# Reordering the last three steps of the second FFN/attention stream across PE, VectorE and the Pool queue

A Trainium2 kernel in raw Bass, reviewed for correctness before it was run.

## The reference

~~~python
import numpy as np
import jax
import jax.numpy as jnp
def _softmax(x, axis=-1):
    return jax.nn.softmax(x, axis=axis)
def _gelu(x):
    return jax.nn.gelu(x, approximate=True)
def _silu(x):
    return jax.nn.silu(x)
def _sigmoid(x):
    return jax.nn.sigmoid(x)
def _layernorm(x, axis=-1, eps=1e-05):
    m = jnp.mean(x, axis=axis, keepdims=True)
    v = jnp.var(x, axis=axis, keepdims=True)
    return (x - m) / jnp.sqrt(v + eps)
def _scatter_add(tgt, idx, src, axis=0):
    return tgt.at[idx].add(src)
def _segment_sum(src, seg, n):
    return jax.ops.segment_sum(src, seg, n)
kernel_name = 'mk_macaron_d1_jaxref_r8_043eac'
def setup_inputs(seed: int=0):
    np.random.seed(seed)
    _w = jnp.asarray
    def _L0_attn_setup():
        import jax, jax.numpy as jnp
        import numpy as np
        from jax import lax
        N_EMBD = 128
        N_HEAD = 16
        HEAD_DIM = N_EMBD // N_HEAD
        EPS = 1e-06
        B, T = (4, 256)
        def _feature_map(x):
            return jax.nn.elu(x) + 1.0
        key = jax.random.key(seed)
        ks = jax.random.split(key, 5)
        scale = 1.0 / np.sqrt(N_EMBD)
        return {'x': jax.random.normal(ks[0], (B, T, N_EMBD), jnp.float32), 'W_attn': jax.random.normal(ks[1], (N_EMBD, 3 * N_EMBD), jnp.float32) * scale, 'b_attn': jax.random.normal(ks[2], (3 * N_EMBD,), jnp.float32) * 0.01, 'W_proj': jax.random.normal(ks[3], (N_EMBD, N_EMBD), jnp.float32) * scale, 'b_proj': jax.random.normal(ks[4], (N_EMBD,), jnp.float32) * 0.01}
    _L0_attn_in = _L0_attn_setup()
    def _L0_ffn_setup():
        import jax, jax.numpy as jnp
        import numpy as np
        B, S = (4, 64)
        H = 128
        I = 352
        E = 8
        K = 2
        IS = 176
        key = jax.random.key(seed)
        ks = jax.random.split(key, 8)
        def init(k, shape, fan_in):
            return (jax.random.normal(k, shape, jnp.float32) / np.sqrt(fan_in)).astype(jnp.float32)
        return {'hidden_states': jax.random.normal(ks[0], (B, S, H), jnp.float32), 'gate_w': init(ks[1], (H, E), H), 'Wg': init(ks[2], (E, H, I), H), 'Wu': init(ks[3], (E, H, I), H), 'Wd': init(ks[4], (E, I, H), I), 'Sg': init(ks[5], (H, IS), H), 'Su': init(ks[6], (H, IS), H), 'Sd': init(ks[7], (IS, H), IS)}
    _L0_ffn_in = _L0_ffn_setup()
    _d = {'L0_attn_x': _L0_attn_in['x'], 'L0_attn_W_attn': _L0_attn_in['W_attn'], 'L0_attn_b_attn': _L0_attn_in['b_attn'], 'L0_attn_W_proj': _L0_attn_in['W_proj'], 'L0_attn_b_proj': _L0_attn_in['b_proj'], 'L0_ffn_gate_w': _L0_ffn_in['gate_w'], 'L0_ffn_Wg': _L0_ffn_in['Wg'], 'L0_ffn_Wu': _L0_ffn_in['Wu'], 'L0_ffn_Wd': _L0_ffn_in['Wd'], 'L0_ffn_Sg': _L0_ffn_in['Sg'], 'L0_ffn_Su': _L0_ffn_in['Su'], 'L0_ffn_Sd': _L0_ffn_in['Sd']}
    _x0 = _d['L0_attn_x']
    _d['L0_attn_x'] = jax.random.normal(jax.random.fold_in(jax.random.key(seed), 1), (32, 256, 128), dtype=_x0.dtype)
    del _x0
    return _d
def reference(L0_attn_x, L0_attn_W_attn, L0_attn_b_attn, L0_attn_W_proj, L0_attn_b_proj, L0_ffn_gate_w, L0_ffn_Wg, L0_ffn_Wu, L0_ffn_Wd, L0_ffn_Sg, L0_ffn_Su, L0_ffn_Sd):
    def _L0_attn_ref(x, W_attn, b_attn, W_proj, b_proj):
        import jax, jax.numpy as jnp
        import numpy as np
        from jax import lax
        N_EMBD = 128
        N_HEAD = 16
        HEAD_DIM = N_EMBD // N_HEAD
        EPS = 1e-06
        B, T = (4, 256)
        def _feature_map(x):
            return jax.nn.elu(x) + 1.0
        Bb, Tt, C = x.shape
        qkv = x @ W_attn + b_attn
        q, k, v = jnp.split(qkv, 3, axis=-1)
        def to_heads(t):
            return t.reshape(Bb, Tt, N_HEAD, HEAD_DIM).transpose(1, 0, 2, 3)
        q = _feature_map(to_heads(q))
        k = _feature_map(to_heads(k))
        v = to_heads(v)
        def step(carry, inp):
            kv, ksum = carry
            qt, kt, vt = inp
            kv = kv + kt[..., :, None] * vt[..., None, :]
            ksum = ksum + kt
            num = jnp.einsum('bhi,bhij->bhj', qt, kv)
            den = jnp.einsum('bhi,bhi->bh', qt, ksum)[..., None] + EPS
            return ((kv, ksum), num / den)
        init = (jnp.zeros((Bb, N_HEAD, HEAD_DIM, HEAD_DIM), x.dtype), jnp.zeros((Bb, N_HEAD, HEAD_DIM), x.dtype))
        _, y = lax.scan(step, init, (q, k, v))
        y = y.transpose(1, 0, 2, 3).reshape(Bb, Tt, C)
        return y @ W_proj + b_proj
    def _L0_ffn_ref(hidden_states, gate_w, Wg, Wu, Wd, Sg, Su, Sd):
        import jax, jax.numpy as jnp
        import numpy as np
        B, S = (4, 64)
        H = 128
        I = 352
        E = 8
        K = 2
        IS = 176
        b, s, h = hidden_states.shape
        x = hidden_states.reshape(-1, h)
        T = x.shape[0]
        logits = x @ gate_w
        top_v, top_i = jax.lax.top_k(logits, K)
        top_p = jax.nn.softmax(top_v, axis=-1)
        combine = jnp.zeros((T, E), x.dtype).at[jnp.arange(T)[:, None], top_i].add(top_p)
        g = jnp.einsum('th,ehi->tei', x, Wg)
        u = jnp.einsum('th,ehi->tei', x, Wu)
        d = jnp.einsum('tei,eih->teh', jax.nn.silu(g) * u, Wd)
        expert_out = jnp.einsum('te,teh->th', combine, d)
        shared = jax.nn.silu(x @ Sg) * (x @ Su) @ Sd
        return (expert_out + shared).reshape(b, s, h)
    x = L0_attn_x
    x = x + 0.5 * _L0_ffn_ref(_layernorm(x, axis=-1), L0_ffn_gate_w, L0_ffn_Wg, L0_ffn_Wu, L0_ffn_Wd, L0_ffn_Sg, L0_ffn_Su, L0_ffn_Sd)
    x = x + _L0_attn_ref(_layernorm(x, axis=-1), L0_attn_W_attn, L0_attn_b_attn, L0_attn_W_proj, L0_attn_b_proj)
    x = x + 0.5 * _L0_ffn_ref(_layernorm(x, axis=-1), L0_ffn_gate_w, L0_ffn_Wg, L0_ffn_Wu, L0_ffn_Wd, L0_ffn_Sg, L0_ffn_Su, L0_ffn_Sd)
    return x
_drawn_inputs = setup_inputs
def setup_inputs(seed=0):
    import zlib
    import numpy as np
    out = dict(_drawn_inputs(seed))
    spreads = {}
    factors = {'L0_attn_b_attn': 3.526, 'L0_attn_b_proj': 3.795}
    for name, (base, spread) in spreads.items():
        noise = np.random.default_rng([zlib.crc32(name.encode()), seed]).standard_normal(out[name].shape)
        drawn = base * np.exp(spread * noise) if base else spread * noise
        out[name] = jnp.asarray(drawn.astype(out[name].dtype))
    for name, factor in factors.items():
        out[name] = (out[name] * factor).astype(out[name].dtype)
    return out
~~~

## The kernel before

This version passed the check below.

Parts that the change does not touch are left out, as marked.

~~~python
import math
from contextlib import ExitStack
import concourse.bass as bass
from concourse import mybir
F32, F16, I32, U32 = mybir.dt.float32, mybir.dt.float16, mybir.dt.int32, mybir.dt.uint32
ALU = mybir.AluOpType
ACT = mybir.ActivationFunctionType
AX = mybir.AxisListType
P = 128
D = 128
E = 8
K = 2
FI = 352
FS = 176
B, S = 32, 256
T = B * S
TILE = P
NJ = 4
GT = NJ * TILE
NG = T // GT
HEADS, HD = 16, 8
BLK = 256
HALVES = BLK // P
NBLK = T * K // BLK + E
NC = 3
FP = NC * P
SC = 2
UNITS = SC
SW = FS // SC
REGION = T + BLK
ROWS = E * REGION + E * BLK
WORDS = 130
NOTOK = float(1 << 20)
SX, SWT, SH, SBIAS = 10, 8, 2, 10
SF = SX
ONE_ROW = 32
KAPPA = 1.0 / 0.3755206739412637 ** 2
R1, R2 = -3.3344031124410334, 4.997372853377801
EPS_LN, EPS_DEN = 1e-5, 1e-6
VD = HD + 1
KW = HEADS * HD
KVW = KW * VD
PHASES = 5
LAST = 4
MERGED = 12
COMPLETE = 10
XE = 4
ROWS_AHEAD = 4
def macaron(nc, x, w_attn, b_attn, w_proj, b_proj, gate_w, wg, wu, wd, sg, su, sd, out):
    ctx = ExitStack()
    with ctx:
        def sb(name, shape, dt=F32):
            return ctx.enter_context(nc.sbuf_tensor(name, shape, dt))
        def ps(name, shape, dt=F32):
            return ctx.enter_context(nc.psum_tensor(name, shape, dt))
        def sem(name):
            return ctx.enter_context(nc.semaphore(name))
        routed = nc.dram_tensor("routed_rows", (ROWS, WORDS), F32).ap()
        result = nc.dram_tensor("expert_results", (K * T, D), F32).ap()
        X = sb("X", [P, T // P * D])
        PR = sb("PR", [P, NG * NJ * K])
        WGU = sb("WGU", [P, 2, 2 * E * FP], F16)
        WG, WU = WGU[:, :, 0:E * FP], WGU[:, :, E * FP:2 * E * FP]
        WD = sb("WD", [P, 2, E * NC * D], F16)
        GW = sb("GW", [P, 2, E], F16)
        SGW = sb("SGW", [P, 2, FS], F16)
        SUW = sb("SUW", [P, 2, FS], F16)
        SDW = sb("SDW", [SW, SC * D])
        AW = sb("AW", [P, 3 * D])
        PW = sb("PW", [P, D])
        WSIZE = E * NC * D
# ... lines 72 to 146 left out
        YL = [reused("p (j k d) -> p j k d", j=NJ, k=K, d=D) for u in range(LAST)]
# ... lines 148 to 160 left out
        PSUM = ps("PSUM", [P, 8 * 512])
        def bank(n, m=1):
            return PSUM[:, 512 * n:512 * (n + m)]
        PT = bank(0).bitcast(F16)
        PL = bank(1)
        PG = [bank(3), bank(4)]
        PS = [[(bank(2), bank(4)), (bank(3), bank(5))], [(bank(3), bank(4)), (bank(3), bank(4))]]
        PQKV = bank(3, 2).rearrange("p (a c) -> p a c", a=2)
        PT32 = bank(0)
        TOTAL = PL[:, 112:112 + VD * HEADS + P]
        CARRY = PL[:, 112:112 + VD * HEADS]
        PXN = bank(7).rearrange("p (j d) -> p j d", j=NJ)
        POS = [bank(6), bank(2)]
        PKV = bank(5, 3)[:, 3 * 512 - KVW:3 * 512]
        PE_T = bank(7).bitcast(F16)
        PE_Y = bank(6)
        PTAB = bank(7)
        SUM_BEFORE, SUM_ALL, SUM_UPTO = PTAB[:, 0:P], PTAB[:, P:P + 1], PTAB[:, P + 8:P + 9]
        SUM_OFFSET, SUM_EXPERT = PTAB[:, 256:256 + NBLK], PTAB[:, 384:384 + NBLK]
# ... lines 180 to 392 left out
        def _(pool):
# ... lines 394 to 397 left out
            pool.memset(rows_p[:, :], 0.0)
            pool.memset(ones32[:, :], 1.0)
            pool.memset(ident[:, :], 0.0)
            pool.memset(ident32[:, :], 0.0)
# ... lines 402 to 418 left out
            pool.affine_select(out=before[:, :], in_=ones16[:, :], compare_op=ALU.is_gt, fill=0.0, base=0,
                               pattern=[[1, P]], channel_multiplier=-1)
            pool.affine_select(out=upto[:, :], in_=ones32[:, :], compare_op=ALU.is_ge, fill=0.0, base=0,
                               pattern=[[1, P]], channel_multiplier=-1)
            pool.affine_select(out=is_row[:, :], in_=is_row[:, :], compare_op=ALU.not_equal, fill=1.0, base=0,
                               pattern=[[-1, 2]], channel_multiplier=1)
            heads = same_head[:, 0:VD * HEADS].rearrange("p (v h) -> p v h", v=VD)
            pool.affine_select(out=heads, in_=heads, compare_op=ALU.is_ge, fill=0.0, base=0,
                               pattern=[[0, VD], [-HD, HEADS]], channel_multiplier=1)
            pool.drain()
            pool.affine_select(out=heads, in_=heads, compare_op=ALU.is_ge, fill=0.0, base=HD - 1,
                               pattern=[[0, VD], [HD, HEADS]], channel_multiplier=-1)
            pool.iota(expert_no[:, :, :], [[0, NJ], [1, E]], base=0, channel_multiplier=0,
                      allow_small_or_imprecise_dtypes=True)
            pool.iota(block_no[:, :], [[1, NBLK]], base=0, channel_multiplier=0,
                      allow_small_or_imprecise_dtypes=True)
            pool.iota(region0[:, :], [[REGION, E]], base=0, channel_multiplier=0,
                      allow_small_or_imprecise_dtypes=True)
            pool.iota(block_row[:, :], [[BLK, NBLK]], base=0, channel_multiplier=0,
                      allow_small_or_imprecise_dtypes=True)
            for v in range(ROWS_AHEAD):
                pool.iota(row[v][:, :, WORDS - 2], [[K, NJ]], base=(v if v < 3 else v - ROWS_AHEAD) * K * GT, channel_multiplier=K * NJ,
                          allow_small_or_imprecise_dtypes=True)
            pool.drain().then_inc(s_constants, 1)
            def scatter(n, u, ks=range(K)):
                if 0 in ks:
                    pool.wait_ge(s_placed_rows, n + 1)
                    pool.wait_ge(s_row_words, n + 1)
                    if not isinstance(n, int) or n >= NG:
                        pool.tensor_tensor(ticket[:, u:u + 1], ones32[:, 0:1], ones32[:, 0:1], ALU.mult).then_inc(s_ticket, 1)
                for k in ks:
                    for j in range(NJ):
                        pool.indirect_dma_start(routed, bass.IndirectOffsetOnAxis(ap=idx[u][:, k, j:j + 1], axis=0),
                                                row[u][:, j, :], None).then_inc(s_scattered[u], 16)
            def results(n, u):
                if isinstance(n, int) and n in (NBLK - 1, 2 * NBLK - 1):
                    pool.drain().then_inc(s_carrier, 1)
                    return
                pool.wait_ge(s_block_results, n + 1)
                pool.tensor_tensor(carrier[:, u:u + 1], ones32[:, 0:1], ones32[:, 0:1], ALU.mult).then_inc(s_carrier, 1)
                for h in range(HALVES):
                    pool.indirect_dma_start(result, bass.IndirectOffsetOnAxis(ap=eidx[u][:, h:h + 1], axis=0),
                                            ey[u][:, h, :], None, bounds_check=K * T - 1, oob_is_err=False
                                            ).then_inc(s_results[u], 16)
            def outer(m, q, a):
                pool.wait_ge(s_features, m * 2 + (q + 1))
                k4 = qk[:, q, a, D:2 * D].rearrange("p (j h i) -> p j h i", j=1, h=HEADS).to_broadcast([P, HD, HEADS, HD])
                v4 = val[:, q, a, 1:VD, :].rearrange("p j (h i) -> p j h i", i=1).to_broadcast([P, HD, HEADS, HD])
                pool.tensor_tensor(kv[:, q, a, :].rearrange("p (j h i) -> p j h i", j=HD, h=HEADS), k4, v4, ALU.mult
                                   ).then_inc(s_outer, 1)
            def combine(g):
                pool.wait_ge(s_weighed, g - (MERGED - 1))
                for k in range(K):
                    pool.tensor_tensor(X3(g), X3(g), YL[g % LAST][:, :, k, :], ALU.add)
                    last = pool.drain()
                last.then_inc(s_combined, 1)
            def row_low(n, u):
                pool.wait_ge(s_norm_high, n + 1)
                pool.tensor_tensor(row[u][:, :, D // 2:D].bitcast(F16), xn[:, 0, :, :],
                                   row[u][:, :, 0:D // 2].bitcast(F16), ALU.subtract).then_inc(s_norm_low, 1)
            for f in range(2):
                ffn[0] = f
                if f == 0:
                    for n in range(NG):
                        scatter(n, n % ROWS_AHEAD)
                else:
                    def step(m, u, route, attend, ready, settle):
                        if attend:
                            outer(m + 1, 1, 1)
                        split = isinstance(m, int) and m == NG - 1
                        if split:
                            scatter(m + (NG - 1), 1 - u, range(1))
                        if route:
                            row_low(m + NG, u)
                        if ready:
                            outer(m + 2, 0, 0)
                            outer(m + 2, 0, 1)
                            outer(m + 2, 1, 0)
                        for g in rest_of(m):
                            combine(g)
                        if settle:
                            scatter(m + (NG - 1), 1 - u, range(1, K) if split else range(K))
                    streams_of(pool, step)
                for v in range(ROWS_AHEAD):
                    pool.wait_ge(s_scattered[v], scattered(f, v))
                phase_end(pool, f + 1)
                pairs(pool, f * NBLK, (f + 1) * NBLK, results)
                if f:
                    for u in range(2):
                        pool.wait_ge(s_results[u], 16 * HALVES * (NBLK // 2 - u) * 2)
                    phase_end(pool, 3)
        @block.scalar
        def _(act):
            def part(dst, src):
                return act.activation(dst, src, ACT.Copy, scale=float(2 ** SWT))
            def expert_weights(w, b):
                if not isinstance(w, int):
                    for q in range(2):
                        act.wait_ge(s_expert_weights[q], 16)
                else:
                    act.wait_ge(s_expert_weights[2], 16 * NC)
                for dst, src in weight_parts(w, b):
# ... lines 521 to 528 left out
            def norm_first(g, v, known):
                act.wait_ge(s_deviations, known)
                wait(act, s_norm_low, g)
                normalize(PXN, v, g)
                act.drain()
            def high_first(g, v):
                wait(act, s_scattered[v], (g - v) * (16 * K * NJ // ROWS_AHEAD))
                act.activation(row[v][:, :, 0:D // 2].bitcast(F16), PXN, ACT.Copy).then_inc(s_norm_high, 1)
            def norm(n, u, g):
                act.wait_ge(s_deviations, g + (NG + 3))
                normalize(xn[:, 0, :, :], 0, g)
                act.drain()
            def high(n, u, g):
                act.wait_ge(s_scattered[u], (g - u) * (16 * K * NJ // 2) + 16 * K * NJ * NG // ROWS_AHEAD)
                act.activation(row[u][:, :, 0:D // 2].bitcast(F16), xn[:, 0, :, :], ACT.Copy).then_inc(s_norm_high, 1)
            def evacuate(n, u):
                act.wait_ge(s_norm_turned, n + 1)
# ... lines 546 to 553 left out
            def words(n, v, g, added=None):
                tanh(n)
                if added is not None:
                    act.wait_ge(s_projected, added + 1)
                act.activation(row[v][:, :, WORDS - 1], which[:, :, 0], ACT.Copy)
                if added is not None:
                    residual(added)
                if not isinstance(n, int) or n >= ROWS_AHEAD:
                    act.activation(row[v][:, :, WORDS - 2], row[v][:, :, WORDS - 2], ACT.Copy,
                                   bias=float((2 if ffn[0] else ROWS_AHEAD) * K * GT))
                act.drain()
                pr = PR[:, cols(g, NJ * K)].rearrange("p (j k) -> p j k", k=K)
                for k in range(K):
                    last = act.activation(pr[:, :, k], th[:, :], ACT.Copy, scale=0.5 - k, bias=0.5)
                last.then_inc(s_row_words, 1)
            def norm_attention(m):
                act.wait_ge(s_deviations, m + (NG + 1))
                normalize(xn[:, 1, :, :], 1, m).then_inc(s_attn_rows, 1)
            def norm_evacuate(m):
                act.wait_ge(s_attn_turned, m + 1)
# ... lines 574 to 640 left out
            def first_ffn(n, v, i=None, b=None):
# ... lines 642 to 664 left out
                elif n == 14:
                    attention_weights()
            def streams(m, u, route, attend, ready, settle):
                n = m + NG
                if settle:
# ... lines 670 to 717 left out
        def _(pe):
# ... lines 719 to 727 left out
            def transposes(n, u, m=None, ready=False):
                pe.wait_ge(s_norm_low, n + 1)
                if m is None:
                    wait(pe, s_xT, n)
# ... lines 732 to 736 left out
            def logits(n, u, carried=0):
                pe.wait_ge(s_xT, n + 1)
                wait(pe, s_placed_rows, n)
                wait(pe, s_carried, carried)
                for j in range(NJ):
# ... lines 742 to 761 left out
            def ups(n, u):
                wait(pe, s_shared_hidden, n * UNITS)
                for c in range(UNITS):
                    w = slice(c * SW, (c + 1) * SW)
                    product(PS[0][c][1][0:SW, :], [SUW[:, 0, w], SUW[:, 1, w]], [xT[u][:, a, :] for a in range(2)]
                            ).then_inc(s_shared_ups, 1)
            def positions(n):
                pe.wait_ge(s_chosen, n + 1)
                pos = PL[:, 64:64 + (NJ + 1) * E]
# ... lines 771 to 785 left out
            def block_sums(f):
# ... lines 787 to 790 left out
                pe.matmul(SUM_OFFSET, offset_turned[:, :], past[:, :], start=True, stop=True).then_inc(s_block_sums, 1)
            def down(n, u, m=None):
                pe.wait_ge(s_shared_hidden, n * UNITS + UNITS)
                if m is None:
# ... lines 795 to 835 left out
            def total_products(m, q):
                if q:
                    pe.wait_ge(s_placed_rows, m + (NG - 1))
                else:
                    wait(pe, s_carried, 2 * m)
# ... lines 841 to 843 left out
            def carry(m, q):
                pe.wait_ge(s_total, 2 * m + (q + 1))
                pe.matmul(CARRY, total[:, q, VD * HEADS:VD * HEADS + P], total[:, q, 0:VD * HEADS], start=True, stop=True).then_inc(s_carry, 1)
            def y_transposes(m, route):
                pe.wait_ge(s_y, m + 1)
                if route:
# ... lines 850 to 854 left out
                mm.then_inc(s_y_turned, 1)
            def project_tokens(m):
                if not isinstance(m, int) or m > 1:
                    pe.wait_ge(s_shared_added, m + (NG - 1))
# ... lines 859 to 881 left out
            def number(v):
                return pe.snap(numbers[v], min_val=0, max_val=E - 1)
            def block_gate_up(n, u, e, ahead=None, v=0):
                pe.wait_ge(s_block_T, n + 1)
                wait(pe, s_block_hidden, n - 1)
# ... lines 887 to 904 left out
            def experts(f):
                n0, n1 = f * NBLK, (f + 1) * NBLK
                PASS = 2 * XE
                def step(m, v, e, turn=True, down=True, read=True):
                    n, u, w = m + n0, v % 2, (v + 1) % XE
                    if turn:
# ... lines 911 to 919 left out
                step(0, 0, e, down=False)
                step(1, 1, e, down=False)
                with pe.Fori(0, (NBLK - 4) // PASS) as i:
                    e = [number(v) for v in range(XE)]
# ... lines 924 to 945 left out
            def first_ffn(n, v, i=None, b=None):
                u = v % 2
                edge = isinstance(n, int)
                positions(n)
                if not edge or 0 < n < NG - 1:
                    transposes(n + 1, (v + 1) % 4)
                gates(n, u)
                ups(n, u)
                if edge and n == 0:
                    transposes(1, 1)
                if not edge or n < NG - 1:
                    logits(n + 1, 1 - u)
                if edge and n == NG - 1:
                    fresh_sums(0)
                    block_sums(0)
                if not edge or n > 0:
                    down(n - 1, 1 - u)
                if not edge or 0 < n < NG - 1:
                    keep_warm(6)
            def streams(m, u, route, attend, ready, settle):
                n = m + NG
                if settle:
                    last = isinstance(m, int) and m >= NG - 1
                    if last:
                        pe.wait_ge(s_shared_hidden, (n - 1) * UNITS)
                    else:
                        pe.wait_ge(s_qkv_parts, (m + 1) * 2 + 2)
                        pe.wait_ge(s_features, (m + 1) * 2 + 2)
                    gate_up(n - 1, 1 - u, 0)
                    if isinstance(m, int) and m == NG:
                        fresh_sums(1)
                if attend:
                    running_sums(m + 1, 0, 1)
                if settle:
                    gate_up(n - 1, 1 - u, 1)
                if attend:
                    running_sums(m + 1, 1, 0)
                if ready and not (isinstance(m, int) and m == -2):
                    attention_transposes(m + 2)
                if attend:
                    total_products(m + 1, 1)
                if ready and not (isinstance(m, int) and m == -2):
                    for a in range(2):
                        qkv_products(m + 2, 0, a)
                if attend:
                    running_sums(m + 1, 1, 1)
                    carry(m + 1, 1)
                if route:
                    transposes(n, u, m, ready)
                if ready:
                    total_products(m + 2, 0)
                    for a in range(2):
                        qkv_products(m + 2, 1, a)
                if isinstance(m, int) and m == NG:
                    block_sums(1)
                if isinstance(m, int) and m == NG - 1:
                    logits(n, u)
                if settle:
                    if isinstance(m, int) and m == NG:
                        pe.wait_ge(s_shared_added, n - 1)
                        down(n - 1, 1 - u, m - 1)
                    else:
                        down(n - 1, 1 - u, m)
                if ready:
                    carry(m + 2, 0)
                    running_sums(m + 2, 0, 0)
                if route and attend:
                    logits(n, u, 2 * m + 5 if ready else 2 * m + 4)
                if attend:
                    y_transposes(m + 1, route)
                ahead = isinstance(m, int) and m == NG - 2
                if attend:
                    project_tokens(m + 1)
                if ahead:
                    positions(n)
                if attend:
                    project(m + 1)
                if route and not ahead:
                    positions(n)
            ffn[0] = 0
            transposes(0, 0)
            pe.wait_ge(s_gates_low, 1)
            logits(0, 0)
            groups(pe, first_ffn)
            down(NG - 1, 1)
            phase_end(pe, 1)
            experts(0)
            ffn[0] = 1
            pe.wait_ge(s_projection, 16 * HD)
            streams_of(pe, streams)
            phase_end(pe, 2)
            experts(1)
            phase_end(pe, 3)
        @block.vector
        def _(dve):
            def low(dst, src, high, scale):
                return dve.scalar_tensor_tensor(out=dst, in0=src, scalar=float(2 ** scale), in1=high,
                                                op0=ALU.mult, op1=ALU.subtract)
            def e3(ap, n):
                return ap.rearrange("p (e i) -> p e i", e=E)[:, :, 0:n]
# ... lines 1046 to 1060 left out
            def deviations(count, first=0, last=2):
                q = slice(first, last)
                v, y, a, h = var[:, q, :], rstd[:, q, :], newton[:, q, :], shift[:, q, :]
                dve.drain()
                dve.tensor_scalar(v, mv[:, q, :, 1], EPS_LN, KAPPA * 2.0 ** (-2 * SX), ALU.add, ALU.mult)
                dve.drain()
                dve.tensor_scalar(y.bitcast(I32), v.bitcast(I32), -0.5, float(0x5f3759df), ALU.mult, ALU.add)
                dve.drain()
                dve.tensor_tensor(a, y, y, ALU.mult)
                dve.drain()
                dve.tensor_tensor(a, a, v, ALU.mult)
                dve.drain()
                dve.scalar_tensor_tensor(out=h, in0=a, scalar=R1, in1=a, op0=ALU.add, op1=ALU.mult)
                dve.drain()
                dve.scalar_tensor_tensor(out=y, in0=h, scalar=R2, in1=y, op0=ALU.add, op1=ALU.mult)
                dve.drain()
                dve.tensor_tensor(a, y, y, ALU.mult)
                dve.drain()
                dve.scalar_tensor_tensor(out=a, in0=a, scalar=-0.5 / KAPPA, in1=v, op0=ALU.mult, op1=ALU.mult)
                dve.drain()
                dve.scalar_tensor_tensor(out=y, in0=a, scalar=1.5, in1=y, op0=ALU.add, op1=ALU.mult)
                dve.drain()
                dve.scalar_tensor_tensor(out=shift[:, q, :], in0=mv[:, q, :, 0], scalar=-1.0, in1=y, op0=ALU.mult,
                                         op1=ALU.mult).then_inc(s_deviations, count)
            def choose(n, u, g):
                wait(dve, s_row_words, n)
                dve.wait_ge(s_logits, n + 1)
                dve.tensor_reduce(lg[:, :, :], PL[:, 0:NJ * 2 * E].rearrange("p (j b e) -> p j e b", j=NJ, b=2), AX.X, ALU.add)
# ... lines 1089 to 1092 left out
                for j in range(NJ):
                    dve.max_index(which[:, j, :], top[:, j, :], lg[:, j, :])
                dve.tensor_tensor(margin[:, :], top[:, :, 0], top[:, :, 1], ALU.subtract).then_inc(s_margin, 1)
                dve.drain()
                dve.tensor_tensor(pick[:, :, :, :],
# ... lines 1098 to 1102 left out
            def place(n, u, g):
# ... lines 1104 to 1112 left out
                dve.drain()
                dve.tensor_reduce(idx[u][:, :, :], pk[:, :, :, :], AX.X, ALU.max).then_inc(s_placed_rows, 1)
            def shared(n, u, c):
                dve.wait_ge(s_shared_silu, n * UNITS + (c + 1))
# ... lines 1117 to 1119 left out
                dve.scalar_tensor_tensor(out=hidden[u][:, c, :], in0=PS[ffn[0]][c][1][0:SW, :], scalar=2.0 ** -(SX + SWT),
                                         in1=ssil[:, c, :], op0=ALU.mult, op1=ALU.mult).then_inc(s_shared_hidden, 1)
            def shared_add(n, g):
                dve.wait_ge(s_shared_out, n + 1)
                xg = X[:, cols(g, GT)]
                dve.scalar_tensor_tensor(out=xg, in0=POS[ffn[0]], scalar=0.5, in1=xg,
                                         op0=ALU.mult, op1=ALU.add).then_inc(s_shared_added, 1)
            def ends():
                dve.drain()
                dve.tensor_copy(base_i[:, :], counts[:, NG * E:(NG + 1) * E]).then_inc(s_row_ends, 1)
            def tables(f):
# ... lines 1131 to 1137 left out
                dve.drain()
                dve.tensor_tensor(fresh[:, :], nb[:, E:(NG + 1) * E], nb[:, 0:NG * E], ALU.subtract).then_inc(s_fresh, 1)
            def tables_sums(f):
                dve.wait_ge(s_fresh_turned, f + 1)
# ... lines 1142 to 1147 left out
                dve.tensor_scalar(past[:, :], block_no[:, :], last_block[:, 0:1], None, ALU.is_ge)
                dve.tensor_tensor(offset_step[:, :], offset[:, 1:NG * E + 1], offset[:, 0:NG * E], ALU.subtract).then_inc(s_offsets, 1)
            def tables_rows(f):
                dve.wait_ge(s_offsets_turned, f + 1)
# ... lines 1152 to 1160 left out
            def block_mult(n, u):
                dve.wait_ge(s_block_silu, n + 1)
                at = 1536 * u + NC * BLK
                dve.scalar_tensor_tensor(out=eh32[u][:, :], in0=PSUM[:, at:at + NC * BLK], scalar=2.0 ** (SH - SX - SWT),
                                         in1=esil[u][:, :], op0=ALU.mult, op1=ALU.mult).then_inc(s_block_hidden, 1)
            def block_copy(n, v):
                dve.wait_ge(s_block_turned, n + 1)
# ... lines 1168 to 1175 left out
            def experts(f):
                n0, n1 = f * NBLK, (f + 1) * NBLK
                def step(n, v, ahead=True, merge=None):
                    u = v % 2
                    block_low(n - 1, 1 - u)
# ... lines 1181 to 1203 left out
                for b in range(XE):
                    step(n0 + (LAST + MERGED) * XE + 2 + b, (2 + b) % XE, ahead=b < XE - 1, merge=(MERGED, 0, b) if f else None)
                    if f == 0 and b == 0:
                        moments(1, 0)
                    if f == 0 and b == 1:
                        deviations(1, 1, 2)
                step(n1 - 2, 2, ahead=False)
                block_low(n1 - 2, 0)
                dve.drain().then_inc(s_block_T, 1)
# ... lines 1213 to 1215 left out
            def combine_part(f, g, u, j, k):
# ... lines 1217 to 1219 left out
                last = dve.scalar_tensor_tensor(out=x1, in0=YL[u][:, j, k, :], scalar=PR[:, cols(g, NJ * K, j * K + k, 1)],
                                                in1=x1, op0=ALU.mult, op1=ALU.add)
                if j == NJ - 1 and k == K - 1:
                    last.then_inc(s_combined, 1)
# ... lines 1224 to 1232 left out
            def multiply(m, q, a):
# ... lines 1234 to 1236 left out
                pr = prod[:, a, 0:KVW + a * VD * HEADS].rearrange("p (v h i) -> p v h i", v=VD, h=HEADS)
                dve.tensor_tensor(pr[:, :, :, 0:HD], PKV[:, :].rearrange("p (v h i) -> p v h i", v=VD, h=HEADS), q3, ALU.mult
                                  ).then_inc(s_sums_read, 1)
            def reduce(m, q, a):
                if a:
                    dve.wait_ge(s_carried, 2 * m + (q + 1))
                dve.tensor_reduce(num[:, 2 * q + a, :, :], prod[:, a, 0:KVW + a * VD * HEADS].rearrange("p (v h i) -> p v h i", v=VD, h=HEADS), AX.X, ALU.add)
            def attend(m, q, a):
                multiply(m, q, a)
                dve.drain()
                reduce(m, q, a)
            def mask_total(m, q):
                dve.wait_ge(s_total_products, 2 * m + (q + 1))
                dve.tensor_tensor(total[:, q, :], TOTAL, same_head[:, :], ALU.mult
                                  ).then_inc(s_total, 1)
            def divide(m):
                dve.drain()
                dve.tensor_scalar(rden[:, :, :], num[:, :, 0, :], EPS_DEN * 4.0 ** SF, None, ALU.add)
                dve.drain()
                dve.reciprocal(rden[:, :, :], rden[:, :, :])
                dve.drain()
                dve.tensor_tensor(y32[:, :, :].rearrange("p j (i h) -> p j i h", h=HEADS), num[:, :, 1:VD, :],
                                  rden[:, :, :].rearrange("p j (i h) -> p j i h", i=1).to_broadcast([P, NJ, HD, HEADS]),
                                  ALU.mult).then_inc(s_y, 1)
            dve.wait_ge(s_first_tokens, 32)
            def row_low(n, u):
                dve.wait_ge(s_norm_high, n + 1)
                dve.tensor_tensor(row[u][:, :, D // 2:D].bitcast(F16), PXN,
                                  row[u][:, :, 0:D // 2].bitcast(F16), ALU.subtract).then_inc(s_norm_low, 1)
            def attention_weights():
                dve.wait_ge(s_weights_high, 13)
                low(bias_l[:, :], bias_f[:, :], bias[:, :], SBIAS)
                dve.drain()
                dve.tensor_scalar(bias_l[:, :], bias_l[:, :], is_row[:, 1:2], None, ALU.mult)
                dve.drain()
                dve.scalar_tensor_tensor(out=bias[:, :], in0=bias[:, :], scalar=is_row[:, 0:1], in1=bias_l[:, :],
                                         op0=ALU.mult, op1=ALU.add)
                dve.drain()
                dve.memset(bias[ONE_ROW:ONE_ROW + 1, 0:2 * D], 2.0 ** SBIAS)
                dve.memset(rows_a[ONE_ROW:ONE_ROW + 1, :], 2.0 ** (SF - SBIAS))
            def first_ffn(n, v, i=None, b=None):
                u = v % 2
                edge = isinstance(n, int)
                if edge and n == 0:
                    place(0, 0, 0)
                    deviations(3, 1, 4)
                if edge and n == NG - 1:
                    ends()
# ... lines 1285 to 1293 left out
                if edge and n == 0:
                    row_low(1, 1)
                    dve.wait_ge(s_tokens, 16 * (NG - 4))
                    moments(0, 4)
                if not edge or n < NG - 1:
                    choose(n + 1, (v + 1) % 4, n + 1)
                if edge and n == 0:
                    place(1, 1, 1)
                    moments(1, 5)
                if not edge or n < NG - 2:
                    row_low(n + 2, (v + 2) % 4)
                if not edge or 0 < n < NG - 1:
                    place(n + 1, (v + 1) % 4, n + 1)
                if not edge or n > 0:
                    shared_add(n - 1, n - 1)
                if edge and n == 1:
                    deviations(1, 3, 4)
# ... lines 1311 to 1328 left out
                o += n
            last.then_inc(s_gates_low, 1)
            row_low(0, 0)
            dve.wait_ge(s_constants, 1)
            dve.tensor_copy(counts[:, 0:E], region0[:, :])
            dve.wait_ge(s_second_tokens, 32)
            moments(2, 2)
            moments(3, 3)
            choose(0, 0, 0)
            groups(dve, first_ffn)
            shared_add(NG - 1, NG - 1)
            phase_end(dve, 1)
            experts(0)
            def streams(m, u, route, attending, ready, settle):
                n = m + NG
                if isinstance(m, int) and m == NG:
                    place(n - 1, 1 - u, m - 1)
                    ends()
                    tables(1)
                    shared(n - 1, 1 - u, 0)
                    tables_sums(1)
                    shared(n - 1, 1 - u, 1)
                    tables_rows(1)
                    shared_add(n - 1, m - 1)
                    return
                last = isinstance(m, int) and m == NG - 1
                if last:
                    place(n - 1, 1 - u, m - 1)
                if route:
                    dve.wait_ge(s_attention_added, m + 1)
                    moments(0, m)
                if settle:
                    shared(n - 1, 1 - u, 0)
                if attending:
                    multiply(m + 1, 0, 1)
                if (route or ready) and not (isinstance(m, int) and m == -2):
                    deviations(1)
                elif attending:
                    dve.drain()
                if attending:
                    reduce(m + 1, 0, 1)
                if settle:
                    shared(n - 1, 1 - u, 1)
                if settle:
                    if not last:
                        place(n - 1, 1 - u, m - 1)
                if attending:
                    attend(m + 1, 1, 0)
                    mask_total(m + 1, 1)
                if ready:
                    features(m + 2, 0)
                if ready and not (isinstance(m, int) and m == NG - 3):
                    if not isinstance(m, int) or m > 0:
                        dve.wait_ge(s_combined, NG)
                    moments(1, m + 3)
                if attending:
                    attend(m + 1, 1, 1)
                if ready:
                    mask_total(m + 2, 0)
                    features(m + 2, 1)
                if attending:
                    divide(m + 1)
                if last:
                    choose(n, u, m)
                if settle:
                    shared_add(n - 1, m - 1)
                if route and not last:
                    choose(n, u, m)
                if ready:
                    attend(m + 2, 0, 0)
            ffn[0] = 1
            for u in range(2):
                dve.tensor_scalar(row[u][:, :, WORDS - 2], row[u][:, :, WORDS - 2], float(-K * (T - 2 * GT)), None, ALU.add)
            streams_of(dve, streams)
            phase_end(dve, 2)
            experts(1)
            for g in range(MERGED + 1, NG):
                combine_rest(1, g)
            phase_end(dve, 3)
_INS = ['L0_attn_x', 'L0_attn_W_attn', 'L0_attn_b_attn', 'L0_attn_W_proj', 'L0_attn_b_proj', 'L0_ffn_gate_w',
        'L0_ffn_Wg', 'L0_ffn_Wu', 'L0_ffn_Wd', 'L0_ffn_Sg', 'L0_ffn_Su', 'L0_ffn_Sd']
def kernel(**inputs):
    import numpy as _np
# ... lines 1412 to 1416 left out
    for name in _INS:
# ... lines 1418 to 1421 left out
        args.append(nc.dram_tensor(f"in_{name}_dram", a.shape, _mybir.dt.from_np(a.dtype), kind="ExternalInput").ap())
    args.append(nc.dram_tensor("out_0_dram", (T, D), _mybir.dt.float32, kind="ExternalOutput").ap())
# ... lines 1424 to 1427 left out
~~~

## The change

The change shortens the tail of the software-pipelined stream, steps `NG-2`, `NG-1` and `NG`. At `NG-2` the shared down-projection and its residual add move forward, so `project_tokens` can run before the `y` transposes. At `NG-1` the low half of the last normalised rows is computed on VectorE instead of Pool, `positions` runs ahead of the down-projection, and the shared add slips into step `NG`. With no `row_low` left in Pool's step `NG-1`, the split scatter becomes one whole scatter again.

~~~diff
--- before.py
+++ after.py
@@ -439,15 +439,14 @@
             for v in range(ROWS_AHEAD):
                 pool.iota(row[v][:, :, WORDS - 2], [[K, NJ]], base=(v if v < 3 else v - ROWS_AHEAD) * K * GT, channel_multiplier=K * NJ,
                           allow_small_or_imprecise_dtypes=True)
             pool.drain().then_inc(s_constants, 1)
-            def scatter(n, u, ks=range(K)):
-                if 0 in ks:
-                    pool.wait_ge(s_placed_rows, n + 1)
-                    pool.wait_ge(s_row_words, n + 1)
-                    if not isinstance(n, int) or n >= NG:
-                        pool.tensor_tensor(ticket[:, u:u + 1], ones32[:, 0:1], ones32[:, 0:1], ALU.mult).then_inc(s_ticket, 1)
-                for k in ks:
+            def scatter(n, u):
+                pool.wait_ge(s_placed_rows, n + 1)
+                pool.wait_ge(s_row_words, n + 1)
+                if not isinstance(n, int) or n >= NG:
+                    pool.tensor_tensor(ticket[:, u:u + 1], ones32[:, 0:1], ones32[:, 0:1], ALU.mult).then_inc(s_ticket, 1)
+                for k in range(K):
                     for j in range(NJ):
                         pool.indirect_dma_start(routed, bass.IndirectOffsetOnAxis(ap=idx[u][:, k, j:j + 1], axis=0),
                                                 row[u][:, j, :], None).then_inc(s_scattered[u], 16)
             def results(n, u):
@@ -484,21 +483,18 @@
                 else:
                     def step(m, u, route, attend, ready, settle):
                         if attend:
                             outer(m + 1, 1, 1)
-                        split = isinstance(m, int) and m == NG - 1
-                        if split:
-                            scatter(m + (NG - 1), 1 - u, range(1))
-                        if route:
+                        if route and not (isinstance(m, int) and m == NG - 1):
                             row_low(m + NG, u)
                         if ready:
                             outer(m + 2, 0, 0)
                             outer(m + 2, 0, 1)
                             outer(m + 2, 1, 0)
                         for g in rest_of(m):
                             combine(g)
                         if settle:
-                            scatter(m + (NG - 1), 1 - u, range(1, K) if split else range(K))
+                            scatter(m + (NG - 1), 1 - u)
                     streams_of(pool, step)
                 for v in range(ROWS_AHEAD):
                     pool.wait_ge(s_scattered[v], scattered(f, v))
                 phase_end(pool, f + 1)
@@ -986,8 +982,10 @@
                     total_products(m + 1, 1)
                 if ready and not (isinstance(m, int) and m == -2):
                     for a in range(2):
                         qkv_products(m + 2, 0, a)
+                if isinstance(m, int) and m == NG - 2:
+                    down(n - 1, 1 - u, m)
                 if attend:
                     running_sums(m + 1, 1, 1)
                     carry(m + 1, 1)
                 if route:
@@ -999,9 +997,10 @@
                 if isinstance(m, int) and m == NG:
                     block_sums(1)
                 if isinstance(m, int) and m == NG - 1:
                     logits(n, u)
-                if settle:
+                    positions(n)
+                if settle and not (isinstance(m, int) and m == NG - 2):
                     if isinstance(m, int) and m == NG:
                         pe.wait_ge(s_shared_added, n - 1)
                         down(n - 1, 1 - u, m - 1)
                     else:
@@ -1010,18 +1009,20 @@
                     carry(m + 2, 0)
                     running_sums(m + 2, 0, 0)
                 if route and attend:
                     logits(n, u, 2 * m + 5 if ready else 2 * m + 4)
+                ahead = isinstance(m, int) and m == NG - 2
+                if ahead:
+                    project_tokens(m + 1)
                 if attend:
                     y_transposes(m + 1, route)
-                ahead = isinstance(m, int) and m == NG - 2
-                if attend:
+                if attend and not ahead:
                     project_tokens(m + 1)
                 if ahead:
                     positions(n)
                 if attend:
                     project(m + 1)
-                if route and not ahead:
+                if route and attend and not ahead:
                     positions(n)
             ffn[0] = 0
             transposes(0, 0)
             pe.wait_ge(s_gates_low, 1)
@@ -1262,8 +1263,12 @@
             def row_low(n, u):
                 dve.wait_ge(s_norm_high, n + 1)
                 dve.tensor_tensor(row[u][:, :, D // 2:D].bitcast(F16), PXN,
                                   row[u][:, :, 0:D // 2].bitcast(F16), ALU.subtract).then_inc(s_norm_low, 1)
+            def row_low_last(n, u):
+                dve.wait_ge(s_norm_high, n + 1)
+                dve.tensor_tensor(row[u][:, :, D // 2:D].bitcast(F16), xn[:, 0, :, :],
+                                  row[u][:, :, 0:D // 2].bitcast(F16), ALU.subtract).then_inc(s_norm_low, 1)
             def attention_weights():
                 dve.wait_ge(s_weights_high, 13)
                 low(bias_l[:, :], bias_f[:, :], bias[:, :], SBIAS)
                 dve.drain()
@@ -1343,8 +1348,9 @@
                 n = m + NG
                 if isinstance(m, int) and m == NG:
                     place(n - 1, 1 - u, m - 1)
                     ends()
+                    shared_add(n - 2, m - 2)
                     tables(1)
                     shared(n - 1, 1 - u, 0)
                     tables_sums(1)
                     shared(n - 1, 1 - u, 1)
@@ -1368,13 +1374,18 @@
                 if attending:
                     reduce(m + 1, 0, 1)
                 if settle:
                     shared(n - 1, 1 - u, 1)
+                if last:
+                    row_low_last(n, u)
                 if settle:
                     if not last:
                         place(n - 1, 1 - u, m - 1)
                 if attending:
                     attend(m + 1, 1, 0)
+                if isinstance(m, int) and m == NG - 2:
+                    shared_add(n - 1, m - 1)
+                if attending:
                     mask_total(m + 1, 1)
                 if ready:
                     features(m + 2, 0)
                 if ready and not (isinstance(m, int) and m == NG - 3):
@@ -1389,9 +1400,9 @@
                 if attending:
                     divide(m + 1)
                 if last:
                     choose(n, u, m)
-                if settle:
+                if settle and (not isinstance(m, int) or m < NG - 2):
                     shared_add(n - 1, m - 1)
                 if route and not last:
                     choose(n, u, m)
                 if ready:
~~~

## The check

The check is the build for the chip, then a run in the instruction-level simulator with its race detector on. The run must end, and the outputs must be finite and agree with the reference within bounds. The ways it can end:

A. it passes
B. a data race: two accesses to the same memory (SBUF, PSUM or DRAM) that nothing orders, a PSUM bank conflict among them
C. a semaphore race: a wait that different increments can meet, or an increment or clear that is not ordered with a wait and can change what the wait sees
D. deadlock or hang: instructions wait on each other for ever, whether the build finds the cycle, the simulator stops, or the run times out
E. NaN or inf turns up in an output or on the way
F. wrong values: finite, but they differ from the reference by more than the check allows
G. a read of memory that was never written or still holds another tile's data, or an access out of bounds
H. the build refuses the kernel: no space, an operand or instruction that the hardware rules do not allow, or a check of the builder such as low-precision accumulation
I. the chip stops the program with an error

## The review, before the run

NG = 16. From how the step flags are used, step 14 has route, attend and settle, step 15 has route and settle, and step 16 has settle only. These tail steps are static ints, as the existing `m == NG - 2` and `m == NG - 3` tests require.

**`s_shared_added` counts.** Phase 0 gives 16, and steps 1 to 13 bring it to 29. Step 14 calls `shared_add(29, 13)` once, in its new place, giving 30. Step 15 calls none, because `m < NG - 2` excludes it. Step 16 calls `shared_add(30, 14)` and then `shared_add(31, 15)`, ending at 32. PE waits for 30 in `project_tokens(15)` and for 31 (`n - 1`) before `down(31)`. Both are reached, and only VectorE increments.

**Bank 2 (`POS[1]`, apparently shared with the projection).**
- `down(29)` no longer follows `transposes(30)`, so the read by `residual(14)` must be ordered another way. `down` waits `s_shared_hidden >= 60`. VectorE produces that only after its own `dve.wait_ge(s_attention_added, m + 1)` in the same step.
- `project_tokens(15)` waits for `shared_add(29)` explicitly.
- `down(31)` waits for `shared_add(30)` explicitly.
- `y_transposes` now falls inside the open projection group. Its extra wait when `route` is set points to bank 0, and `positions` uses bank 1. Neither clears written-bits in bank 2.

**Cycle check, step 14.** VectorE runs `shared(29,1)`, `place(29)`, `attend(15,1,0)`, `shared_add(29)`, `mask_total(15,1)`. PE runs `running_sums(15,1,0)`, then `total_products(15,1)`, which waits `s_placed_rows >= 30`. After that come `down(29)`, `running_sums(15,1,1)` and `carry(15,1)`, which waits `s_total >= 32`. Each wait points backwards in the other engine's order, so there is no cycle. `y_transposes` needs `divide(15)`, which needs nothing from `project_tokens`.

**Cycle check, step 15.** `row_low_last(31)` sits behind `shared(30,1)`. It would deadlock if ScalarE evacuated `transposes(31)` before doing the silu for `(30,1)`. In ordinary steps PE reaches `transposes(n)` only after `total_products` waits for `place(n-1)`, and VectorE places after `shared(n-1,1)`. The common ScalarE order must therefore already do that silu first. `positions(31)` waits `s_chosen >= 32`, and `choose(31)` needs only `logits(31)` and `words(30)`. Then `down(30)` runs. In step 16 `place(31)` and `shared_add(30)` find both results already issued. `tables(1)` follows, so `fresh_sums(1)` is still served.

**`s_norm_low` changes producer.** Pool makes increment 31 and VectorE makes 32. Pool's 31 releases `transposes(30)`, and ScalarE waits for those in `evacuate(30)`. ScalarE then runs `high(31)`, whose `s_norm_high` releases VectorE. The two increments are ordered.

**`row[1]` and `xn[:, 0]`.** `high(31)` waits `s_scattered[1] >= 14*64 + 512 = 1408`. That is 11 scatters of 128, the last being `scatter(29)` from step 14. VectorE's low half then writes columns 64 to 127, disjoint from the two word columns. `scatter(31)` waits for `place(31)`, later on VectorE and past a drain. No later `norm` overwrites `xn[:, 0]`. Shapes and dtypes match Pool's version, and both inputs share a start partition.

**`hidden`.** It is indexed by parity, so `shared(31)` overwrites what `down(29)` read. `shared_add(29)` has already waited for `down(29)`.

**Pool.** There is still one ticket and eight DMAs per scatter, so the `s_scattered` totals are unchanged. The row data of `scatter(30)` is covered by `s_placed_rows >= 31` and `s_row_words >= 31`.

**PL (bank 1).** `logits(31)` waits for `place(30)`, so `positions(31)` cannot overwrite values still being read. `positions` runs once per step: `route and attend and not ahead` excludes 14 and 15, and each has its own call.

**Same-engine hazards.** `place` directly after `choose` already occurred between steps 14 and 15. Numerics are the same subtraction in fp32.

The place that deserves the least trust is `row_low_last` at step 15. It relies on the ScalarE step order, which is not shown and could special-case the last step. The hidden branch of `down` with `m` given comes next.

Chances: A 86%, B 4%, C 2%, D 5%, E 0.5%, F 1%, G 0.5%, H 0.5%, I 0.5%.

Forecast: A

## The result

The version failed with a data race.

~~~text
RaceCondition: Single-core race (core 0)
WRITE(ticket) without proper synchronization with prior op WRITE(ticket) which is Pool instruction #584, but this WRITE is only synchronized with Pool instructions through #583.
Prior Instruction I-3022 :  PL TensorTensor wait:S[s_row_words]>=30 out=[dt.float32@ticket_set+1:[[4, 128], [1, 1]]] in=[dt.float32@ones32_set:[[128, 128], [1, 1]], dt.float32@ones32_set:[[128, 128], [1, 1]]] op=AluOpType.mult  update:S[s_ticket]++1
Current Instruction I-3076 :  PL TensorTensor wait:S[s_row_words]>=32 out=[dt.float32@ticket_set+1:[[4, 128], [1, 1]]] in=[dt.float32@ones32_set:[[128, 128], [1, 1]], dt.float32@ones32_set:[[128, 128], [1, 1]]] op=AluOpType.mult  update:S[s_ticket]++1
~~~

## The repair

A later version passed the same check. Against the failing version:

~~~diff
--- before.py
+++ after.py
@@ -437,19 +437,19 @@
             pool.iota(block_row[:, :], [[BLK, NBLK]], base=0, channel_multiplier=0,
                       allow_small_or_imprecise_dtypes=True)
             for v in range(ROWS_AHEAD):
                 pool.iota(row[v][:, :, WORDS - 2], [[K, NJ]], base=(v if v < 3 else v - ROWS_AHEAD) * K * GT, channel_multiplier=K * NJ,
                           allow_small_or_imprecise_dtypes=True)
             pool.drain().then_inc(s_constants, 1)
             def scatter(n, u):
                 pool.wait_ge(s_placed_rows, n + 1)
                 pool.wait_ge(s_row_words, n + 1)
-                if not isinstance(n, int) or n >= NG:
+                if not isinstance(n, int):
                     pool.tensor_tensor(ticket[:, u:u + 1], ones32[:, 0:1], ones32[:, 0:1], ALU.mult).then_inc(s_ticket, 1)
                 for k in range(K):
                     for j in range(NJ):
                         pool.indirect_dma_start(routed, bass.IndirectOffsetOnAxis(ap=idx[u][:, k, j:j + 1], axis=0),
                                                 row[u][:, j, :], None).then_inc(s_scattered[u], 16)
             def results(n, u):
                 if isinstance(n, int) and n in (NBLK - 1, 2 * NBLK - 1):
                     pool.drain().then_inc(s_carrier, 1)
                     return
~~~

## Why

The race is between two Pool writes of the same scratch column. The line is in `scatter`:

`pool.tensor_tensor(ticket[:, u:u + 1], ones32[:, 0:1], ones32[:, 0:1], ALU.mult).then_inc(s_ticket, 1)`

`scatter` waits for `s_row_words` at `n + 1`, so the message's values 30 and 32 name `scatter(29)` and `scatter(31)`. Pool issues them in steps m = 14 and m = 16, both with column 1 (`ticket_set+1`). Both writers are on Pool, but the detector does not accept program order as proof that the first has completed. With no Pool drain between the two, some increment made by Pool at or after the first ticket must come back to Pool before the second.

**Before the change** that increment was Pool's own `row_low(31)`.
- In step 15 `row_low(m + NG, u)` ran on Pool after the ticket of `scatter(29)`, and it incremented `s_norm_low` to 32.
- PE's `transposes(31)` waits for `s_norm_low` 32. `logits(31)` waits for `s_xT` 32. VectorE's `choose(31)` waits for `s_logits` 32, and `place(31)` follows and raises `s_placed_rows` to 32.
- `scatter(31)` waits for `s_placed_rows` 32 before its ticket, so Pool's progress past the ticket of `scatter(29)` was known there.

The same round trip protects every earlier pair: a column is written again two steps later, and a Pool `row_low` lies between.

**The change** adds `if route and not (isinstance(m, int) and m == NG - 1):` on Pool and does the work in VectorE's `row_low_last`. The 32nd `s_norm_low` now comes from VectorE. The last Pool `row_low` is `row_low(30)`. In step 14's Pool code it stands before `scatter(29)`, with no `outer` between them, since `ready` is off there. The chain to `scatter(31)` therefore proves Pool's progress only to just before the ticket. That agrees with the message: known "through #583", while the ticket is "#584". That #583 is `row_low(30)` fits the code, but the message does not name it.

The wait in `high(31)` for `s_scattered[1]` at 1408 does include the DMAs of `scatter(29)`, issued after its ticket. Completion of those DMAs did not count as completion of the Pool ticket instruction, since the message says knowledge stopped before it.

Column 0 stays ordered: `scatter(28)` runs in step 13, `row_low(30)` in step 14, and `scatter(30)` in step 15.

**The repair** is one condition: `if not isinstance(n, int) or n >= NG:` becomes `if not isinstance(n, int):`. Steps 14 to 16 have integer `n`, so `scatter(29)`, `scatter(30)` and `scatter(31)` write no ticket and neither conflicting access remains. Tickets of the looped steps still have a Pool `row_low` between rewrites. This removes the unordered access; it does not restore the lost ordering. That suffices for the check, since the repaired version passed. It also removes some `s_ticket` increments, and the pass shows that no remaining wait needed them.

The repair leaves the moved `down`, `project_tokens`, `positions` and `shared_add`, and the rejoined scatter, as they were, so none of them fails this check. Keeping the last `row_low` on Pool should also order the pair; not run in this combination.

The evidence does not settle what `s_ticket` is for: no wait on it is printed.

## On a chip

Harm on a chip is unlikely; the objection is mainly the checker's. Both instructions write 1.0 times 1.0 to the same column and no reader of `ticket` is printed, and the Trainium skill's GPSIMD Engine Reference says that each Q7 core serves its own 16 partitions of every instruction and starts the next after finishing its share, so the same core makes both writes in order. This rests on the code and that page; no chip run is shown.

## The review in hindsight

The review missed the fault and forecast a pass. Its Pool paragraph says "There is still one ticket and eight DMAs per scatter, so the `s_scattered` totals are unchanged." That counts the tickets but never asks what orders a ticket write against the earlier write of the same column.

The paragraph on `s_norm_low` came closest. It saw the producer change and concluded "The two increments are ordered." It checked the semaphore itself, not what else Pool's increment had been proving. Its "Same-engine hazards" line considered only VectorE, so Pool's program order was silently taken as enough, although the kernel uses `pool.drain()` between dependent Pool instructions.

The printed code was enough to raise the question, though a wait on `s_ticket` in the omitted lines could have answered it. `ticket[:, u:u + 1]` with `scatter(m + (NG - 1), 1 - u)` rewrites a column every second step. Listing Pool's incrementing instructions from `scatter(29)` to `scatter(31)` leaves, once `row_low(31)` is gone and if `rest_of`, which is not printed, gives no combine in steps 15 and 16, only the tickets themselves and DMA completions. The review even worked out the 1408 wait on those DMAs, but used it only for `row[1]`.

## What to carry to other kernels

When an instruction moves from one engine to another, ask what its semaphore increment proved about the engine it leaves, besides the data it announced. For an engine such as Pool, list every buffer it rewrites, dummy scratch columns included, and find for each pair of writes either an explicit drain of that engine between them or an increment from that engine, on an instruction it executes and not on a nop, at or after the first that returns before the second. In the run above neither program order on Pool nor completion of DMAs issued after the write counted as that proof. Check the last trips separately, where an instruction that recurs in every loop step may be missing.
